# A change to a kernel

A Trainium2 kernel in raw Bass for eight cores. Each change is traced through the code before it is run; then its result is given, and at the end why.

## The inputs

From the reference program:

~~~python
kernel_name = 'mk_seq_preln_d1_jaxref_1024_64b1ea'
def setup_inputs(seed: int = 0):
    np.random.seed(seed)
    _w = jnp.asarray
    def _L0_attn_setup():
        import jax, jax.numpy as jnp
        import numpy as np
        N_IN = 1024
        KSIZE = 31
        PAD_L = 30
        HEADS = 16
        key = jax.random.key(seed)
        k1, k2 = jax.random.split(key)
        B, T, C = (2, 2048, N_IN)
        x = jax.random.normal(k1, (B, T, C), dtype=jnp.float32)
        w_lin = jax.random.normal(k2, (HEADS * KSIZE, C), dtype=jnp.float32) * (1.0 / np.sqrt(C))
        return {'x': x, 'w_lin': w_lin}
    _L0_attn_in = _L0_attn_setup()
    def _L0_ffn_setup():
        import jax, jax.numpy as jnp
        import numpy as np
        THRESH_FACTOR = 0.7
        def ternary_quantize(w):
            delta = THRESH_FACTOR * jnp.mean(jnp.abs(w))
            return jnp.where(w > delta, 1.0, jnp.where(w < -delta, -1.0, 0.0)).astype(w.dtype)
        key = jax.random.key(seed)
        k1, k2, k3 = jax.random.split(key, 3)
        B, S, D_IN, D_OUT = (8, 4096, 1024, 1024)
        inp = {'input': jax.random.normal(k1, (B, S, D_IN), dtype=jnp.float32), 'weight': jax.random.normal(k2, (D_OUT, D_IN), dtype=jnp.float32) * (1.0 / np.sqrt(D_IN)), 'alpha': jnp.ones((1,), dtype=jnp.float32), 'bias': jax.random.normal(k3, (D_OUT,), dtype=jnp.float32) * (1.0 / np.sqrt(D_IN))}
        return inp
    _L0_ffn_in = _L0_ffn_setup()
    _d = {
        "L0_attn_x": _L0_attn_in["x"],
        "L0_attn_w_lin": _L0_attn_in["w_lin"],
        "L0_ffn_weight": _L0_ffn_in["weight"],
        "L0_ffn_alpha": _L0_ffn_in["alpha"],
        "L0_ffn_bias": _L0_ffn_in["bias"],
    }
    _x0 = _d["L0_attn_x"]
    _d["L0_attn_x"] = jax.random.normal(jax.random.fold_in(jax.random.key(seed), 1), (4, 4096, 1024), dtype=_x0.dtype)
    del _x0
    return _d
~~~

## The kernel

This version passes the check below.

~~~python
import contextlib
import numpy as np
import concourse.bass as bass
import concourse.mybir as mybir
from concourse.bass_utils import run_bass_kernel_spmd
F32 = mybir.dt.float32
BF16 = mybir.dt.bfloat16
ALU = mybir.AluOpType
ACT = mybir.ActivationFunctionType
AX = mybir.AxisListType
NCORES = 8
T = 2048
C = 1024
H = 16
K = 31
R = 64
F = H * K
NT = T // 128
NC8 = C // 128
EPS = 1e-5
BROW = 128 * H
BWIN = 64 * H
SROW = BWIN + H
BOFF = 2 * H
NSTG = 2
LT = 1
LN = 2
LS = 3
LB = 3
LX = LB + 1
LA = LX + 1
LF = 7
NI = NT + LF
NX1 = 7
NBN = 3
NXT2 = LF - LX
NSM = 4
EPITCH = H
def build_nc():
    nc = bass.Bass("TRN2", target_bir_lowering=False)
    x_d = nc.dram_tensor("x", [T, C], F32, kind="ExternalInput")
    halo_d = nc.dram_tensor("halo", [32, C], F32, kind="ExternalInput")
    wl_d = nc.dram_tensor("wl", [128, NC8 * F], F32, kind="ExternalInput")
    wt_d = nc.dram_tensor("wt", [128, NC8 * C], F32, kind="ExternalInput")
    bias_d = nc.dram_tensor("bias", [1, C], F32, kind="ExternalInput")
    alpha_d = nc.dram_tensor("alpha", [1, 1], F32, kind="ExternalInput")
    out_d = nc.dram_tensor("out", [T, C], F32, kind="ExternalOutput")
    stage_d = nc.dram_tensor("stage", [NSTG * 128 * SROW + BOFF], BF16, kind="Internal")
    al = nc.alloc_sbuf_tensor
    xs = al("xs", [128, NT * C], F32)
    wtern_at = (nc.sbuf_base + 31) // 32 * 32
    wtern = al("wtern", [128, NC8 * C], BF16)
    wlf = nc.alloc_sbuf_tensor_at("wlf", [128, NC8 * F], F32, offset=wtern_at)
    wlb = al("wlb", [128, NC8 * F], BF16)
    biasb = al("biasb", [128, C], F32)
    xh = al("xh", [64, C], F32)
    ident = al("ident", [128, 128], BF16)
    xn = al("xn", [128, NX1 * C], BF16)
    xhs = al("xhs", [128, NX1 * C], BF16)
    xnT = al("xnT", [128, 2 * C], BF16)
    lg = al("lg", [128, 2 * F], F32)
    ex = al("ex", [128, 2 * K * EPITCH], F32)
    wn = al("wn", [128, 2 * F], BF16)
    zero = al("zero", [128, SROW - F], BF16)
    wtf = al("wtf", [128, NC8 * C], F32)
    bn_at = (nc.sbuf_base + 31) // 32 * 32
    bn = al("bn", [128, NBN * BROW], BF16)
    bnz = nc.alloc_sbuf_tensor_at("bnz", [128, NBN * BROW // 2], F32, offset=bn_at)
    bts = al("bts", [128, 2 * BROW], BF16)
    xn2 = al("xn2", [128, 2 * C], BF16)
    xn2T = al("xn2T", [128, NXT2 * C], BF16)
    onesf = al("onesf", [128, 128], F32)
    alphab = al("alphab", [128, 1], F32)
    nalpha = al("nalpha", [128, 1], F32)
    mhalf = al("mhalf", [128, 1], F32)
    st1 = al("st1", [128, (NT + 1) * 12], F32)
    st2 = al("st2", [128, NT * 12], F32)
    mv1 = al("mv1", [128, (NT + 1) * 2], F32)
    mv2 = al("mv2", [128, NT * 2], F32)
    ve1 = al("ve1", [128, NT + 1], F32)
    rs1 = al("rs1", [128, NT + 1], F32)
    nm1 = al("nm1", [128, NT + 1], F32)
    ve2 = al("ve2", [128, NT], F32)
    rp2 = al("rp2", [128, NT], F32)
    rs2 = al("rs2", [128, NT], F32)
    nm2 = al("nm2", [128, NT], F32)
    mx = al("mx", [128, NSM * H], F32)
    sums = al("sums", [128, NSM * H], F32)
    recs = al("recs", [128, NSM * H], F32)
    absp = al("absp", [128, 16], F32)
    dlt = al("dlt", [128, 2], F32)
    ps_t1 = nc.alloc_psum_tensor("ps_t1", [128, C], BF16)
    ps_t2 = nc.alloc_psum_tensor("ps_t2", [128, C], BF16)
    ps_wp = nc.alloc_psum_tensor("ps_wp", [128, 512], F32)
    ps_bt = nc.alloc_psum_tensor("ps_bt", [128, 1024], BF16)
    ps_pa = nc.alloc_psum_tensor("ps_pa", [128, C], F32)
    ps_ff = [nc.alloc_psum_tensor(f"ps_ff{i}", [128, 512], F32) for i in range(2)]
    stack = contextlib.ExitStack()
    def sem(name):
        return stack.enter_context(nc.semaphore(name))
    s_x = [sem(f"xl{i}") for i in range(NT)]
    s_halo = sem("halo")
    s_wl = [sem(f"wl{i}") for i in range(4)]
    s_wt = [sem(f"wt{i}") for i in range(4)]
    s_ba_ld = sem("bald")
    s_al_ld = sem("alld")
    s_prep = sem("prep")
    s_st = sem("st")
    s_mv1 = sem("mv1")
    s_ln1 = sem("ln1")
    s_n1h = sem("n1h")
    s_n1 = sem("n1")
    s_cast = sem("cast")
    s_casta = sem("casta")
    s_hs = [sem(f"hs{i}") for i in range(NX1)]
    s_t1 = sem("t1")
    s_te1 = sem("te1")
    s_wp = sem("wp")
    s_mx = sem("mx")
    s_sub = sem("sub")
    s_ex = sem("ex")
    s_sum = sem("sum")
    s_rec = sem("rec")
    s_mu = sem("mu")
    s_sw = [sem(f"sw{i}") for i in range(4)]
    s_rd = [sem(f"rd{i}") for i in range(NBN)]
    s_bt = sem("bt")
    s_ge = sem("ge")
    s_ag = sem("ag")
    s_x1 = sem("x1")
    s_st2 = sem("st2")
    s_mv2 = sem("mv2")
    s_ln2 = sem("ln2")
    s_n2 = sem("n2")
    s_ba = sem("ba")
    s_t2 = sem("t2")
    s_te2 = sem("te2")
    s_ff = sem("ff")
    s_out = sem("out")
    s_od = [sem(f"od{i}") for i in range(4)]
    s_absa = sem("absa")
    s_absv = sem("absv")
    s_abst = sem("abst")
    s_tot = sem("tot")
    s_dlt = sem("dlt")
    s_sg = sem("sg")
    s_tern = sem("tern")
    s_zd = sem("zd")
    s_zb = sem("zb")
    block = stack.enter_context(nc.Block())
    def xs_t(i, lo=0, n=C):
        return xs[:, i * C + lo:i * C + lo + n]
    def slot(t, i, n, size):
        s = i % n
        return t[:, s * size:(s + 1) * size]
    def hs_count(i):
        s, use = i % NX1, i // NX1
        return 32 * (use + 1) - (16 if s == 0 else 0)
    @block.sync
    def _(sync):
        sync.dma_start(xh[32:64, :], halo_d[:]).then_inc(s_halo, 16)
        def load_x(i):
            sync.dma_start(xs_t(i), x_d[i * 128:(i + 1) * 128, :]).then_inc(s_x[i], 16)
        load_x(0)
        load_x(1)
        for q in range(4):
            sync.dma_start(wlf[:, 2 * q * F:2 * (q + 1) * F],
                           wl_d[:, 2 * q * F:2 * (q + 1) * F]).then_inc(s_wl[q], 16)
        sync.dma_start(alphab[:], bass.AP(alpha_d, 0, [[0, 128], [1, 1]])).then_inc(s_al_ld, 16)
        load_x(2)
        def half_shift(i):
            sync.wait_ge(s_n1, i + 1)
            if i >= NX1:
                sync.wait_ge(s_ag, i - NX1 + 1)
            sync.dma_start(xhs[64:128, (i % NX1) * C:(i % NX1 + 1) * C],
                           xn[0:64, (i % NX1) * C:(i % NX1 + 1) * C]).then_inc(s_hs[i % NX1], 16)
            if i + 1 < NT:
                j = (i + 1) % NX1
                if i + 1 >= NX1:
                    sync.wait_ge(s_ag, i + 1 - NX1 + 1)
                sync.dma_start(xhs[0:64, j * C:(j + 1) * C],
                               xn[64:128, (i % NX1) * C:(i % NX1 + 1) * C]).then_inc(s_hs[j], 16)
        def stage_write(i):
            sync.wait_ge(s_mu, i + 1)
            if i == 0:
                sync.wait_ge(s_zd, 32)
            if i >= NSTG:
                j = i - NSTG
                sync.wait_ge(s_rd[j % NBN], 64 * (j // NBN + 1))
            sync.dma_start(bass.AP(stage_d, (i % NSTG) * 128 * SROW + BOFF, [[SROW, 128], [1, F]]),
                           wn[:, (i % 2) * F:(i % 2 + 1) * F]).then_inc(s_sw[i % 4], 16)
        def stage_read(i):
            sync.wait_ge(s_sw[i % 4], 16 * (i // 4 + 1))
            if i == 0:
                sync.wait_ge(s_zb, 2)
            if i >= NBN:
                sync.wait_ge(s_bt, 2 * (i - NBN) + 2)
            for j in range(4):
                at = (i % NBN) * BROW + 32 * (j % 2 + 1) * H
                sync.dma_start(bn[32 * j:32 * j + 32, at:at + BWIN],
                               bass.AP(stage_d, ((i % NSTG) * 128 + 32 * j) * SROW,
                                       [[BWIN, 32], [1, BWIN]])).then_inc(s_rd[i % NBN], 16)
        def store(i):
            sync.wait_ge(s_out, 2 * i + 2)
            sync.dma_start(out_d[i * 128:(i + 1) * 128, :], xs_t(i)).then_inc(s_od[i % 4], 16)
        sync.wait_ge(s_zb, 1)
        sync.dma_start(bass.AP(stage_d, BOFF + F, [[NSTG * SROW, 128], [SROW, NSTG], [1, SROW - F]]),
                       bass.AP(zero, 0, [[SROW - F, 128], [0, NSTG], [1, SROW - F]])).then_inc(s_zd, 16)
        sync.dma_start(bass.AP(stage_d, 0, [[BOFF, 1], [1, BOFF]]), zero[0:1, 0:BOFF]).then_inc(s_zd, 16)
        half_shift(0)
        half_shift(1)
        for n in range(NI):
            if n <= LF:
                if n + LN < NT:
                    half_shift(n + LN)
                if 0 <= n - 1 < NT:
                    stage_write(n - 1)
                if 0 <= n - 2 < NT:
                    stage_read(n - 2)
            else:
                if 0 <= n - 2 < NT:
                    stage_read(n - 2)
                if n + LN < NT:
                    half_shift(n + LN)
                if 0 <= n - 1 < NT:
                    stage_write(n - 1)
            if n >= 3 and n + 5 < NT:
                load_x(n + 5)
            if n == 4:
                sync.dma_start(biasb[:], bass.AP(bias_d, 0, [[0, 128], [1, C]])).then_inc(s_ba_ld, 16)
            if 0 <= n - LF < NT:
                store(n - LF)
        for q in range(4):
            sync.wait_ge(s_od[q], 16 * (NT // 4))
    @block.gpsimd
    def _(gpsimd):
        gpsimd.memset(zero[:], 0.0)
        gpsimd.drain().then_inc(s_zb, 1)
        gpsimd.memset(ident[:], 1.0)
        gpsimd.memset(mhalf[:], -0.5)
        gpsimd.memset(onesf[:], 1.0)
        gpsimd.drain()
        gpsimd.affine_select(ident[:], ident[:], [[-1, 128]], ALU.is_equal, 0.0, base=0,
                             channel_multiplier=1)
        gpsimd.memset(xhs[0:32, 0:C], 0.0)
        gpsimd.drain().then_inc(s_prep, 1)
        def ln1(k):
            p = slice(32, 64) if k == 0 else slice(0, 128)
            gpsimd.wait_ge(s_mv1, k + 1)
            gpsimd.tensor_scalar(ve1[p, k:k + 1], mv1[p, 2 * k + 1:2 * k + 2], EPS, None, ALU.add)
            gpsimd.drain()
            gpsimd.tensor_tensor(rs1[p, k:k + 1], ve1[p, k:k + 1], mhalf[p, :], ALU.pow)
            gpsimd.drain()
            gpsimd.tensor_scalar(nm1[p, k:k + 1], mv1[p, 2 * k:2 * k + 1], rs1[p, k:k + 1], -1.0,
                                 ALU.mult, ALU.mult).then_inc(s_ln1, 1)
        def ln2(i):
            gpsimd.wait_ge(s_mv2, i + 1)
            gpsimd.tensor_scalar(ve2[:, i:i + 1], mv2[:, 2 * i + 1:2 * i + 2], EPS, None, ALU.add)
            gpsimd.drain()
            gpsimd.tensor_tensor(rp2[:, i:i + 1], ve2[:, i:i + 1], mhalf[:], ALU.pow)
            gpsimd.drain()
            gpsimd.tensor_scalar(rs2[:, i:i + 1], rp2[:, i:i + 1], alphab[:, 0:1], None, ALU.mult)
            gpsimd.tensor_scalar(nm2[:, i:i + 1], mv2[:, 2 * i:2 * i + 1], rp2[:, i:i + 1],
                                 nalpha[:, 0:1], ALU.mult, ALU.mult).then_inc(s_ln2, 1)
        def weights_mul(i):
            gpsimd.wait_ge(s_rec, i + 1)
            if i >= 2:
                gpsimd.wait_ge(s_sw[(i - 2) % 4], 16 * ((i - 2) // 4 + 1))
            o, e = (i % 2) * F, (i % 2) * K * EPITCH
            gpsimd.tensor_tensor(
                bass.AP(wn, o, [[2 * F, 128], [H, K], [1, H]]),
                bass.AP(ex, e, [[2 * K * EPITCH, 128], [EPITCH, K], [1, H]]),
                bass.AP(recs, (i % NSM) * H, [[NSM * H, 128], [0, K], [1, H]]),
                ALU.mult).then_inc(s_mu, 1)
        def bias_add(i):
            gpsimd.wait_ge(s_n2, i + 1)
            if i == 0:
                gpsimd.wait_ge(s_ba_ld, 16)
            gpsimd.tensor_tensor(xs_t(i), xs_t(i), biasb[:], ALU.add).then_inc(s_ba, 1)
        ln1(0)
        gpsimd.drain()
        ln1(1)
        ln1(2)
        gpsimd.memset(bnz[:], 0.0)
        gpsimd.drain().then_inc(s_zb, 1)
        gpsimd.wait_ge(s_al_ld, 16)
        gpsimd.tensor_scalar(nalpha[:], alphab[:], -1.0, None, ALU.mult)
        gpsimd.drain()
        ln1(3)
        for n in range(NI):
            if 0 <= n - LA < NT:
                bias_add(n - LA)
            if 0 <= n - LX < NT:
                ln2(n - LX)
            if 0 <= n - 1 < NT:
                weights_mul(n - 1)
            if n + LS < NT:
                ln1(n + LS + 1)
        gpsimd.wait_ge(s_out, 2 * NT)
    @block.vector
    def _(vector):
        def stats1_in(k):
            if k == 0:
                return slice(32, 64), xh[32:64, 0:512], xh[32:64, 512:C]
            return slice(0, 128), xs_t(k - 1, 0, 512), xs_t(k - 1, 512, 512)
        def stats1_a(k):
            if k == 0:
                vector.wait_ge(s_halo, 16)
            else:
                vector.wait_ge(s_x[k - 1], 16)
            p, a, _ = stats1_in(k)
            vector.bn_stats(st1[p, 12 * k:12 * k + 6], a)
        def stats1_b(k):
            p, _, b = stats1_in(k)
            vector.bn_stats(st1[p, 12 * k + 6:12 * k + 12], b).then_inc(s_st, 1)
        def aggr1(k):
            p = stats1_in(k)[0]
            vector.wait_ge(s_st, k + 1)
            vector.bn_aggr(mv1[p, 2 * k:2 * k + 2], st1[p, 12 * k:12 * k + 12]).then_inc(s_mv1, 1)
        def residual(i):
            vector.wait_ge(s_ag, i + 1)
            vector.tensor_tensor(xs_t(i), ps_pa[:], xs_t(i), ALU.add).then_inc(s_x1, 1)
        def stats2(i):
            vector.wait_ge(s_x1, i + 1)
            vector.bn_stats(st2[:, 12 * i:12 * i + 6], xs_t(i, 0, 512))
            vector.bn_stats(st2[:, 12 * i + 6:12 * i + 12], xs_t(i, 512, 512)).then_inc(s_st2, 1)
        def aggr2(i):
            vector.wait_ge(s_st2, i + 1)
            vector.bn_aggr(mv2[:, 2 * i:2 * i + 2], st2[:, 12 * i:12 * i + 12]).then_inc(s_mv2, 1)
        def row_max(i):
            vector.wait_ge(s_wp, i + 1)
            vector.tensor_reduce(mx[:, (i % NSM) * H:(i % NSM + 1) * H].unsqueeze(2),
                                 bass.AP(ps_wp, 0, [[512, 128], [1, H], [H, K]]), AX.X, ALU.max,
                                 opt_input=False, opt_output=False).then_inc(s_mx, 1)
        def less_max(i):
            vector.wait_ge(s_mx, i + 1)
            if i >= 2:
                vector.wait_ge(s_ex, i - 1)
            vector.tensor_tensor(bass.AP(lg, (i % 2) * F, [[2 * F, 128], [H, K], [1, H]]),
                                 bass.AP(ps_wp, 0, [[512, 128], [H, K], [1, H]]),
                                 bass.AP(mx, (i % NSM) * H, [[NSM * H, 128], [0, K], [1, H]]),
                                 ALU.subtract).then_inc(s_sub, 1)
        def row_sums(i):
            vector.wait_ge(s_ex, i + 1)
            e = (i % 2) * K * EPITCH
            vector.tensor_reduce(sums[:, (i % NSM) * H:(i % NSM + 1) * H].unsqueeze(2),
                                 bass.AP(ex, e, [[2 * K * EPITCH, 128], [1, H], [EPITCH, K]]), AX.X, ALU.add,
                                 opt_input=False, opt_output=False).then_inc(s_sum, 1)
        def reciprocals(i):
            vector.wait_ge(s_sum, i + 1)
            vector.reciprocal(recs[:, (i % NSM) * H:(i % NSM + 1) * H], sums[:, (i % NSM) * H:(i % NSM + 1) * H]).then_inc(s_rec, 1)
        def out_half(i, hf):
            vector.wait_ge(s_ff, 2 * i + hf + 1)
            vector.wait_ge(s_ba, i + 1)
            vector.tensor_tensor(xs_t(i, 512 * hf, 512), ps_ff[hf][:], xs_t(i, 512 * hf, 512),
                                 ALU.add).then_inc(s_out, 1)
        for k in range(3):
            stats1_a(k)
            stats1_b(k)
            aggr1(k)
        for q in range(0, NC8, 2):
            vector.wait_ge(s_wl[q // 2], 16)
            vector.tensor_copy(wlb[:, q * F:(q + 1) * F], wlf[:, q * F:(q + 1) * F]).then_inc(s_cast, 1)
        stats1_a(3)
        stats1_b(3)
        aggr1(3)
        for n in range(NI):
            if 0 <= n - LX < NT:
                residual(n - LX)
            if 0 <= n - 1 < NT:
                row_sums(n - 1)
            if 0 <= n - LX < NT:
                stats2(n - LX)
            if 0 <= n - 1 < NT:
                reciprocals(n - 1)
            if 0 <= n - LX < NT:
                aggr2(n - LX)
            if n < NT:
                row_max(n)
            if n >= LX and n + LS < NT:
                stats1_a(n + LS + 1)
            if n < NT:
                less_max(n)
            if 0 <= n - LF < NT:
                out_half(n - LF, 0)
            if n < LX:
                stats1_a(n + LS + 1)
            if n + LS < NT:
                stats1_b(n + LS + 1)
            if 0 <= n - LF < NT:
                out_half(n - LF, 1)
            if n + LS < NT:
                aggr1(n + LS + 1)
            if 1 <= n <= 4:
                q = 2 * (n - 1)
                vector.wait_ge(s_wt[q // 2], 16)
                vector.tensor_reduce(absp[:, q:q + 1].unsqueeze(2), wtf[:, q * C:(q + 1) * C].unsqueeze(1),
                                     AX.X, ALU.add, apply_absolute_value=True).then_inc(s_absv, 1)
            if n == 4:
                vector.wait_ge(s_absv, 4)
                vector.wait_ge(s_absa, 4)
                vector.tensor_reduce(absp[:, 8:9].unsqueeze(2), absp[:, 0:8].unsqueeze(1), AX.X,
                                     ALU.add).then_inc(s_abst, 1)
                vector.wait_ge(s_tot, 1)
                vector.tensor_scalar(dlt[:, 0:1], ps_ff[0][:, 0:1], 0.7 / (C * C), None, ALU.mult).then_inc(s_dlt, 1)
            if n in (5, 6):
                for q in range(4 * (n - 5), 4 * (n - 5) + 4):
                    vector.wait_ge(s_sg, q + 1)
                    wt_q = wtern[:, q * C:(q + 1) * C]
                    vector.scalar_tensor_tensor(wt_q, wtf[:, q * C:(q + 1) * C], dlt[:, 0:1], wt_q,
                                                ALU.is_gt, ALU.min).then_inc(s_tern, 1)
    @block.scalar
    def _(scalar):
        def load_wt(q):
            scalar.dma_start(wtf[:, 2 * q * C:2 * (q + 1) * C],
                             wt_d[:, 2 * q * C:2 * (q + 1) * C]).then_inc(s_wt[q], 16)
        def load_x(i):
            scalar.dma_start(xs_t(i), x_d[i * 128:(i + 1) * 128, :]).then_inc(s_x[i], 16)
        def norm1(i):
            scalar.wait_ge(s_ln1, i + 2)
            if i >= NX1:
                scalar.wait_ge(s_ag, i - NX1 + 2)
            scalar.activation(slot(xn, i, NX1, C), xs_t(i), ACT.Identity, bias=nm1[:, i + 1:i + 2],
                              scale=rs1[:, i + 1:i + 2]).then_inc(s_n1, 1)
        def evac_t1(i):
            scalar.wait_ge(s_t1, i + 1)
            if i >= 2:
                scalar.wait_ge(s_wp, i - 1)
            scalar.copy(slot(xnT, i, 2, C), ps_t1[:]).then_inc(s_te1, 1)
        def exps(i):
            scalar.wait_ge(s_sub, i + 1)
            if i >= 2:
                scalar.wait_ge(s_mu, i - 1)
            o, e = (i % 2) * F, (i % 2) * K * EPITCH
            scalar.activation(bass.AP(ex, e, [[2 * K * EPITCH, 128], [EPITCH, K], [1, H]]),
                              bass.AP(lg, o, [[2 * F, 128], [H, K], [1, H]]), ACT.Exp).then_inc(s_ex, 1)
        def evac_band(i, g):
            scalar.wait_ge(s_bt, 2 * i + g + 1)
            if i >= 2 and g == 0:
                scalar.wait_ge(s_ag, i - 1)
            o = (i % 2) * BROW + g * 1024
            scalar.copy(bts[:, o:o + 1024], ps_bt[:]).then_inc(s_ge, 1)
        def norm2(i):
            scalar.wait_ge(s_ln2, i + 1)
            if i >= 2:
                scalar.wait_ge(s_t2, i - 1)
            scalar.activation(slot(xn2, i, 2, C), xs_t(i), ACT.Identity, bias=nm2[:, i:i + 1],
                              scale=rs2[:, i:i + 1]).then_inc(s_n2, 1)
        def evac_t2(i):
            scalar.wait_ge(s_t2, i + 1)
            if i >= NXT2:
                scalar.wait_ge(s_ff, 2 * (i - NXT2) + 2)
            scalar.copy(slot(xn2T, i, NXT2, C), ps_t2[:]).then_inc(s_te2, 1)
        scalar.wait_ge(s_ln1, 1)
        scalar.activation(xhs[32:64, 0:C], xh[32:64, :], ACT.Identity, bias=nm1[32:64, 0:1],
                          scale=rs1[32:64, 0:1]).then_inc(s_n1h, 1)
        norm1(0)
        evac_t1(0)
        norm1(1)
        for q in range(1, NC8, 2):
            scalar.wait_ge(s_wl[q // 2], 16)
            scalar.copy(wlb[:, q * F:(q + 1) * F], wlf[:, q * F:(q + 1) * F]).then_inc(s_casta, 1)
        load_x(3)
        load_wt(0)
        load_x(4)
        for n in range(NI):
            if n + LN < NT:
                norm1(n + LN)
            if 0 <= n - LB < NT:
                evac_band(n - LB, 0)
            if n + LT < NT:
                evac_t1(n + LT)
            if 0 <= n - LB < NT:
                evac_band(n - LB, 1)
            if 0 <= n - LX < NT:
                norm2(n - LX)
            if n < NT:
                exps(n)
            if 0 <= n - LX < NT:
                evac_t2(n - LX)
            if n < 3:
                load_wt(n + 1)
                load_x(n + 5)
            if 1 <= n <= 4:
                q = 2 * (n - 1) + 1
                scalar.wait_ge(s_wt[q // 2], 16)
                if q == 1:
                    scalar.wait_ge(s_cast, 4)
                    scalar.wait_ge(s_casta, 4)
                scalar.activation(wtern[:, q * C:(q + 1) * C], wtf[:, q * C:(q + 1) * C], ACT.Abs,
                                  accum_out=absp[:, q:q + 1]).then_inc(s_absa, 1)
            if n in (5, 6):
                scalar.wait_ge(s_dlt, 1)
                scalar.wait_ge(s_absa, 4)
                for q in range(4 * (n - 5), 4 * (n - 5) + 4):
                    scalar.activation(wtern[:, q * C:(q + 1) * C], wtf[:, q * C:(q + 1) * C], ACT.Sign,
                                      bias=dlt[:, 0:1]).then_inc(s_sg, 1)
    @block.tensor
    def _(tensor):
        tensor.wait_ge(s_prep, 1)
        def transposes1(i):
            tensor.wait_ge(s_n1, i + 1)
            if i >= 1:
                tensor.wait_ge(s_te1, i)
            src = slot(xn, i, NX1, C)
            for cc in range(NC8):
                mm = tensor.transpose(ps_t1[:, cc * 128:(cc + 1) * 128], src[:, cc * 128:(cc + 1) * 128],
                                      ident[:])
            mm.then_inc(s_t1, 1)
        def project(i):
            tensor.wait_ge(s_te1, i + 1)
            if i >= 1:
                tensor.wait_ge(s_sub, i)
            o = (i % 2) * C
            for cc in range(NC8):
                if i == 0:
                    tensor.wait_ge(s_casta if cc % 2 else s_cast, cc // 2 + 1)
                mm = tensor.matmul(ps_wp[:, 0:F], xnT[:, o + cc * 128:o + (cc + 1) * 128],
                                   wlb[:, cc * F:(cc + 1) * F], start=(cc == 0), stop=(cc == NC8 - 1))
            mm.then_inc(s_wp, 1)
        def band_transposes(i, g):
            if g == 0:
                tensor.wait_ge(s_rd[i % NBN], 64 * (i // NBN + 1))
            if 2 * i + g >= 1:
                tensor.wait_ge(s_ge, 2 * i + g)
            o = (i % NBN) * BROW
            for h in range(8):
                band = bass.AP(bn, o + 8 * g + h, [[NBN * BROW, 128], [H, 128]])
                mm = tensor.transpose(ps_bt[:, h * 128:(h + 1) * 128], band, ident[:])
            mm.then_inc(s_bt, 1)
        def aggregate(i):
            tensor.wait_ge(s_hs[i % NX1], hs_count(i))
            if i == 0:
                tensor.wait_ge(s_n1h, 1)
            if i >= 1:
                tensor.wait_ge(s_x1, i)
            o = (i % 2) * BROW
            cur, half = slot(xn, i, NX1, C), slot(xhs, i, NX1, C)
            for h in range(H):
                if h % 8 == 0:
                    tensor.wait_ge(s_ge, 2 * i + h // 8 + 1)
                for hf, src in ((0, half), (1, cur)):
                    q = o + h * 128 + 64 * hf
                    mm = tensor.matmul(ps_pa[64 * hf:64 * hf + 64, h * R:(h + 1) * R], bts[:, q:q + 64],
                                       src[:, h * R:(h + 1) * R], start=True, stop=True)
            mm.then_inc(s_ag, 1)
        def transposes2(i):
            tensor.wait_ge(s_n2, i + 1)
            if i >= 1:
                tensor.wait_ge(s_te2, i)
            src = slot(xn2, i, 2, C)
            for cc in range(NC8):
                mm = tensor.transpose(ps_t2[:, cc * 128:(cc + 1) * 128], src[:, cc * 128:(cc + 1) * 128],
                                      ident[:])
            mm.then_inc(s_t2, 1)
        def feed_forward(i, hf):
            if hf == 0:
                tensor.wait_ge(s_te2, i + 1)
            if i >= 1:
                tensor.wait_ge(s_out, 2 * (i - 1) + hf + 1)
            o = (i % NXT2) * C
            for cc in range(NC8):
                if i == 0 and hf == 0:
                    tensor.wait_ge(s_tern, cc + 1)
                mm = tensor.matmul(ps_ff[hf][:], xn2T[:, o + cc * 128:o + (cc + 1) * 128],
                                   wtern[:, cc * C + 512 * hf:cc * C + 512 * hf + 512],
                                   start=(cc == 0), stop=(cc == NC8 - 1))
            mm.then_inc(s_ff, 1)
        transposes1(0)
        for n in range(NI):
            if n < NT:
                project(n)
            if 0 <= n - LB < NT:
                band_transposes(n - LB, 0)
            if n + LT < NT:
                transposes1(n + LT)
            if 0 <= n - LF < NT:
                feed_forward(n - LF, 0)
            if 0 <= n - LB < NT:
                band_transposes(n - LB, 1)
            if 0 <= n - LF < NT:
                feed_forward(n - LF, 1)
            if 0 <= n - LB < NT:
                aggregate(n - LB)
            if 0 <= n - LX < NT:
                transposes2(n - LX)
            if n == 4:
                tensor.wait_ge(s_abst, 1)
                tensor.matmul(ps_ff[0][:, 0:1], onesf[:], absp[:, 8:9], start=True, stop=True).then_inc(s_tot, 1)
    stack.close()
    return nc
def make_inputs(x, wl, wf, al_, bi):
    x = np.asarray(x, dtype=np.float32)
    wl = np.asarray(wl, dtype=np.float32)
    wf = np.asarray(wf, dtype=np.float32)
    wl = wl.reshape(H, K, C).transpose(1, 0, 2).reshape(F, C)
    wlp = np.ascontiguousarray(wl.T.reshape(NC8, 128, F).transpose(1, 0, 2).reshape(128, NC8 * F))
    wtp = np.ascontiguousarray(wf.T.reshape(NC8, 128, C).transpose(1, 0, 2).reshape(128, NC8 * C))
    al_ = np.asarray(al_, dtype=np.float32).reshape(1, 1)
    bi = np.asarray(bi, dtype=np.float32).reshape(1, C)
    in_maps = []
    for c in range(NCORES):
        seq, half = c // 2, c % 2
        xs_ = np.ascontiguousarray(x[seq, half * T:(half + 1) * T])
        if half == 0:
            haloa = np.zeros((32, C), dtype=np.float32)
        else:
            haloa = np.ascontiguousarray(x[seq, half * T - 32:half * T])
        in_maps.append({"x": xs_, "halo": haloa, "wl": wlp, "wt": wtp, "bias": bi, "alpha": al_})
    return in_maps
def kernel(L0_attn_x, L0_attn_w_lin, L0_ffn_weight, L0_ffn_alpha, L0_ffn_bias):
    in_maps = make_inputs(L0_attn_x, L0_attn_w_lin, L0_ffn_weight, L0_ffn_alpha, L0_ffn_bias)
    nc = build_nc()
    res = run_bass_kernel_spmd(nc, in_maps, core_ids=list(range(NCORES)))
    out = np.empty((4, 4096, C), dtype=np.float32)
    for c in range(NCORES):
        seq, half = c // 2, c % 2
        out[seq, half * T:(half + 1) * T] = res.results[c]["out"]
    return out
~~~

## The check

Each version is built for the chip and then run in the instruction-level simulator with its race detector on. The run must end, and the outputs must be finite and agree with the reference within bounds. A version can fail by a data race, a semaphore race, a deadlock, NaN or inf, wrong values, a read of memory that it has not written, or a refusal by the build. The simulator fills memory that was never written with NaN and refuses most reads of bytes that still belong to an earlier tile. The race detector takes semaphore waits and drains, with what follows from them, as order. Queue order serves between TensorE's matmuls and transposes, except in the row-tile case below; on another engine it does not order a compute instruction's write after an earlier compute instruction's read, whatever the distance. It also counts as data races, when nothing orders them, two engines on one PSUM bank and 32-partition quadrant, reads included; two matmuls from different row tiles of one tiling mode into one bank and quadrant; and two Pool instructions in which different Q7 cores both read or both write the same 16 partitions, the cores being counted from each operand's start partition. A wait on an engine's compute instruction covers its earlier compute instructions. Most reads of SBUF or PSUM bytes last written under another tensor's name are refused, padding included.

## Change 1, to the kernel above

~~~diff
--- before.py
+++ after.py
@@ -34,6 +34,7 @@
 NX1 = 7
 NBN = 3
 NXT2 = LF - LX
+WTD = 512
 NSM = 4
 EPITCH = H
 def build_nc():
@@ -41,7 +42,7 @@
     x_d = nc.dram_tensor("x", [T, C], F32, kind="ExternalInput")
     halo_d = nc.dram_tensor("halo", [32, C], F32, kind="ExternalInput")
     wl_d = nc.dram_tensor("wl", [128, NC8 * F], F32, kind="ExternalInput")
-    wt_d = nc.dram_tensor("wt", [128, NC8 * C], F32, kind="ExternalInput")
+    wt_d = nc.dram_tensor("wt", [4 * 2 * C // WTD, 128, WTD], F32, kind="ExternalInput")
     bias_d = nc.dram_tensor("bias", [1, C], F32, kind="ExternalInput")
     alpha_d = nc.dram_tensor("alpha", [1, 1], F32, kind="ExternalInput")
     out_d = nc.dram_tensor("out", [T, C], F32, kind="ExternalOutput")
@@ -158,16 +159,22 @@
         return 32 * (use + 1) - (16 if s == 0 else 0)
     @block.sync
     def _(sync):
-        sync.dma_start(xh[32:64, :], halo_d[:]).then_inc(s_halo, 16)
+        def load_halo():
+            sync.dma_start(xh[32:64, :], halo_d[:]).then_inc(s_halo, 16)
         def load_x(i):
             sync.dma_start(xs_t(i), x_d[i * 128:(i + 1) * 128, :]).then_inc(s_x[i], 16)
-        load_x(0)
-        load_x(1)
-        for q in range(4):
+        def load_wl(q):
             sync.dma_start(wlf[:, 2 * q * F:2 * (q + 1) * F],
                            wl_d[:, 2 * q * F:2 * (q + 1) * F]).then_inc(s_wl[q], 16)
-        sync.dma_start(alphab[:], bass.AP(alpha_d, 0, [[0, 128], [1, 1]])).then_inc(s_al_ld, 16)
-        load_x(2)
+        def load_alpha():
+            sync.dma_start(alphab[:], bass.AP(alpha_d, 0, [[0, 128], [1, 1]])).then_inc(s_al_ld, 16)
+        def load_bias():
+            sync.dma_start(biasb[:], bass.AP(bias_d, 0, [[0, 128], [1, C]])).then_inc(s_ba_ld, 16)
+        def clear_stage():
+            sync.wait_ge(s_zb, 1)
+            sync.dma_start(bass.AP(stage_d, BOFF + F, [[NSTG * SROW, 128], [SROW, NSTG], [1, SROW - F]]),
+                           bass.AP(zero, 0, [[SROW - F, 128], [0, NSTG], [1, SROW - F]])).then_inc(s_zd, 16)
+            sync.dma_start(bass.AP(stage_d, 0, [[BOFF, 1], [1, BOFF]]), zero[0:1, 0:BOFF]).then_inc(s_zd, 16)
         def half_shift(i):
             sync.wait_ge(s_n1, i + 1)
             if i >= NX1:
@@ -203,10 +210,16 @@
         def store(i):
             sync.wait_ge(s_out, 2 * i + 2)
             sync.dma_start(out_d[i * 128:(i + 1) * 128, :], xs_t(i)).then_inc(s_od[i % 4], 16)
-        sync.wait_ge(s_zb, 1)
-        sync.dma_start(bass.AP(stage_d, BOFF + F, [[NSTG * SROW, 128], [SROW, NSTG], [1, SROW - F]]),
-                       bass.AP(zero, 0, [[SROW - F, 128], [0, NSTG], [1, SROW - F]])).then_inc(s_zd, 16)
-        sync.dma_start(bass.AP(stage_d, 0, [[BOFF, 1], [1, BOFF]]), zero[0:1, 0:BOFF]).then_inc(s_zd, 16)
+        load_halo()
+        load_x(0)
+        load_x(1)
+        for q in range(4):
+            load_wl(q)
+        load_alpha()
+        load_x(2)
+        load_x(3)
+        load_x(4)
+        clear_stage()
         half_shift(0)
         half_shift(1)
         for n in range(NI):
@@ -224,10 +237,10 @@
                     half_shift(n + LN)
                 if 0 <= n - 1 < NT:
                     stage_write(n - 1)
-            if n >= 3 and n + 5 < NT:
+            if n >= 0 and n + 5 < NT:
                 load_x(n + 5)
             if n == 4:
-                sync.dma_start(biasb[:], bass.AP(bias_d, 0, [[0, 128], [1, C]])).then_inc(s_ba_ld, 16)
+                load_bias()
             if 0 <= n - LF < NT:
                 store(n - LF)
         for q in range(4):
@@ -253,6 +266,8 @@
             gpsimd.drain()
             gpsimd.tensor_scalar(nm1[p, k:k + 1], mv1[p, 2 * k:2 * k + 1], rs1[p, k:k + 1], -1.0,
                                  ALU.mult, ALU.mult).then_inc(s_ln1, 1)
+            if k == 0:
+                gpsimd.drain()
         def ln2(i):
             gpsimd.wait_ge(s_mv2, i + 1)
             gpsimd.tensor_scalar(ve2[:, i:i + 1], mv2[:, 2 * i + 1:2 * i + 2], EPS, None, ALU.add)
@@ -277,15 +292,18 @@
             if i == 0:
                 gpsimd.wait_ge(s_ba_ld, 16)
             gpsimd.tensor_tensor(xs_t(i), xs_t(i), biasb[:], ALU.add).then_inc(s_ba, 1)
+        def clear_bands():
+            gpsimd.memset(bnz[:], 0.0)
+            gpsimd.drain().then_inc(s_zb, 1)
+        def negate_alpha():
+            gpsimd.wait_ge(s_al_ld, 16)
+            gpsimd.tensor_scalar(nalpha[:], alphab[:], -1.0, None, ALU.mult)
+            gpsimd.drain()
         ln1(0)
-        gpsimd.drain()
         ln1(1)
         ln1(2)
-        gpsimd.memset(bnz[:], 0.0)
-        gpsimd.drain().then_inc(s_zb, 1)
-        gpsimd.wait_ge(s_al_ld, 16)
-        gpsimd.tensor_scalar(nalpha[:], alphab[:], -1.0, None, ALU.mult)
-        gpsimd.drain()
+        clear_bands()
+        negate_alpha()
         ln1(3)
         for n in range(NI):
             if 0 <= n - LA < NT:
@@ -303,15 +321,13 @@
             if k == 0:
                 return slice(32, 64), xh[32:64, 0:512], xh[32:64, 512:C]
             return slice(0, 128), xs_t(k - 1, 0, 512), xs_t(k - 1, 512, 512)
-        def stats1_a(k):
+        def stats1(k):
             if k == 0:
                 vector.wait_ge(s_halo, 16)
             else:
                 vector.wait_ge(s_x[k - 1], 16)
-            p, a, _ = stats1_in(k)
+            p, a, b = stats1_in(k)
             vector.bn_stats(st1[p, 12 * k:12 * k + 6], a)
-        def stats1_b(k):
-            p, _, b = stats1_in(k)
             vector.bn_stats(st1[p, 12 * k + 6:12 * k + 12], b).then_inc(s_st, 1)
         def aggr1(k):
             p = stats1_in(k)[0]
@@ -354,15 +370,32 @@
             vector.wait_ge(s_ba, i + 1)
             vector.tensor_tensor(xs_t(i, 512 * hf, 512), ps_ff[hf][:], xs_t(i, 512 * hf, 512),
                                  ALU.add).then_inc(s_out, 1)
+        def cast(q):
+            vector.wait_ge(s_wl[q // 2], 16)
+            vector.tensor_copy(wlb[:, q * F:(q + 1) * F], wlf[:, q * F:(q + 1) * F]).then_inc(s_cast, 1)
+        def abs_sum(q):
+            vector.wait_ge(s_wt[q // 2], 16)
+            vector.tensor_reduce(absp[:, q:q + 1].unsqueeze(2), wtf[:, q * C:(q + 1) * C].unsqueeze(1),
+                                 AX.X, ALU.add, apply_absolute_value=True).then_inc(s_absv, 1)
+        def abs_total():
+            vector.wait_ge(s_absv, 4)
+            vector.wait_ge(s_absa, 4)
+            vector.tensor_reduce(absp[:, 8:9].unsqueeze(2), absp[:, 0:8].unsqueeze(1), AX.X,
+                                 ALU.add).then_inc(s_abst, 1)
+        def delta():
+            vector.wait_ge(s_tot, 1)
+            vector.tensor_scalar(dlt[:, 0:1], ps_ff[0][:, 0:1], 0.7 / (C * C), None, ALU.mult).then_inc(s_dlt, 1)
+        def ternary(q):
+            vector.wait_ge(s_sg, q + 1)
+            wt_q = wtern[:, q * C:(q + 1) * C]
+            vector.scalar_tensor_tensor(wt_q, wtf[:, q * C:(q + 1) * C], dlt[:, 0:1], wt_q,
+                                        ALU.is_gt, ALU.min).then_inc(s_tern, 1)
         for k in range(3):
-            stats1_a(k)
-            stats1_b(k)
+            stats1(k)
             aggr1(k)
         for q in range(0, NC8, 2):
-            vector.wait_ge(s_wl[q // 2], 16)
-            vector.tensor_copy(wlb[:, q * F:(q + 1) * F], wlf[:, q * F:(q + 1) * F]).then_inc(s_cast, 1)
-        stats1_a(3)
-        stats1_b(3)
+            cast(q)
+        stats1(3)
         aggr1(3)
         for n in range(NI):
             if 0 <= n - LX < NT:
@@ -377,45 +410,26 @@
                 aggr2(n - LX)
             if n < NT:
                 row_max(n)
-            if n >= LX and n + LS < NT:
-                stats1_a(n + LS + 1)
             if n < NT:
                 less_max(n)
             if 0 <= n - LF < NT:
                 out_half(n - LF, 0)
-            if n < LX:
-                stats1_a(n + LS + 1)
             if n + LS < NT:
-                stats1_b(n + LS + 1)
+                stats1(n + LS + 1)
             if 0 <= n - LF < NT:
                 out_half(n - LF, 1)
             if n + LS < NT:
                 aggr1(n + LS + 1)
             if 1 <= n <= 4:
-                q = 2 * (n - 1)
-                vector.wait_ge(s_wt[q // 2], 16)
-                vector.tensor_reduce(absp[:, q:q + 1].unsqueeze(2), wtf[:, q * C:(q + 1) * C].unsqueeze(1),
-                                     AX.X, ALU.add, apply_absolute_value=True).then_inc(s_absv, 1)
+                abs_sum(2 * (n - 1))
             if n == 4:
-                vector.wait_ge(s_absv, 4)
-                vector.wait_ge(s_absa, 4)
-                vector.tensor_reduce(absp[:, 8:9].unsqueeze(2), absp[:, 0:8].unsqueeze(1), AX.X,
-                                     ALU.add).then_inc(s_abst, 1)
-                vector.wait_ge(s_tot, 1)
-                vector.tensor_scalar(dlt[:, 0:1], ps_ff[0][:, 0:1], 0.7 / (C * C), None, ALU.mult).then_inc(s_dlt, 1)
+                abs_total()
+                delta()
             if n in (5, 6):
                 for q in range(4 * (n - 5), 4 * (n - 5) + 4):
-                    vector.wait_ge(s_sg, q + 1)
-                    wt_q = wtern[:, q * C:(q + 1) * C]
-                    vector.scalar_tensor_tensor(wt_q, wtf[:, q * C:(q + 1) * C], dlt[:, 0:1], wt_q,
-                                                ALU.is_gt, ALU.min).then_inc(s_tern, 1)
+                    ternary(q)
     @block.scalar
     def _(scalar):
-        def load_wt(q):
-            scalar.dma_start(wtf[:, 2 * q * C:2 * (q + 1) * C],
-                             wt_d[:, 2 * q * C:2 * (q + 1) * C]).then_inc(s_wt[q], 16)
-        def load_x(i):
-            scalar.dma_start(xs_t(i), x_d[i * 128:(i + 1) * 128, :]).then_inc(s_x[i], 16)
         def norm1(i):
             scalar.wait_ge(s_ln1, i + 2)
             if i >= NX1:
@@ -451,18 +465,37 @@
             if i >= NXT2:
                 scalar.wait_ge(s_ff, 2 * (i - NXT2) + 2)
             scalar.copy(slot(xn2T, i, NXT2, C), ps_t2[:]).then_inc(s_te2, 1)
-        scalar.wait_ge(s_ln1, 1)
-        scalar.activation(xhs[32:64, 0:C], xh[32:64, :], ACT.Identity, bias=nm1[32:64, 0:1],
-                          scale=rs1[32:64, 0:1]).then_inc(s_n1h, 1)
+        def norm_halo():
+            scalar.wait_ge(s_ln1, 1)
+            scalar.activation(xhs[32:64, 0:C], xh[32:64, :], ACT.Identity, bias=nm1[32:64, 0:1],
+                              scale=rs1[32:64, 0:1]).then_inc(s_n1h, 1)
+        def cast(q):
+            scalar.wait_ge(s_wl[q // 2], 16)
+            scalar.copy(wlb[:, q * F:(q + 1) * F], wlf[:, q * F:(q + 1) * F]).then_inc(s_casta, 1)
+        def abs_sum(q):
+            scalar.wait_ge(s_wt[q // 2], 16)
+            if q == 1:
+                scalar.wait_ge(s_cast, 4)
+                scalar.wait_ge(s_casta, 4)
+            scalar.activation(wtern[:, q * C:(q + 1) * C], wtf[:, q * C:(q + 1) * C], ACT.Abs,
+                              accum_out=absp[:, q:q + 1]).then_inc(s_absa, 1)
+        def sign(q):
+            if q == 0:
+                scalar.wait_ge(s_dlt, 1)
+                scalar.wait_ge(s_absa, 4)
+            scalar.activation(wtern[:, q * C:(q + 1) * C], wtf[:, q * C:(q + 1) * C], ACT.Sign,
+                              bias=dlt[:, 0:1]).then_inc(s_sg, 1)
+        def load_wt(q):
+            scalar.dma_start(bass.AP(wtf, 2 * q * C, [[NC8 * C, 128], [WTD, 2 * C // WTD], [1, WTD]]),
+                             bass.AP(wt_d, q * 128 * 2 * C, [[WTD, 128], [128 * WTD, 2 * C // WTD], [1, WTD]])).then_inc(s_wt[q], 16)
+        norm_halo()
+        for q in range(4):
+            load_wt(q)
         norm1(0)
         evac_t1(0)
         norm1(1)
         for q in range(1, NC8, 2):
-            scalar.wait_ge(s_wl[q // 2], 16)
-            scalar.copy(wlb[:, q * F:(q + 1) * F], wlf[:, q * F:(q + 1) * F]).then_inc(s_casta, 1)
-        load_x(3)
-        load_wt(0)
-        load_x(4)
+            cast(q)
         for n in range(NI):
             if n + LN < NT:
                 norm1(n + LN)
@@ -478,23 +511,11 @@
                 exps(n)
             if 0 <= n - LX < NT:
                 evac_t2(n - LX)
-            if n < 3:
-                load_wt(n + 1)
-                load_x(n + 5)
             if 1 <= n <= 4:
-                q = 2 * (n - 1) + 1
-                scalar.wait_ge(s_wt[q // 2], 16)
-                if q == 1:
-                    scalar.wait_ge(s_cast, 4)
-                    scalar.wait_ge(s_casta, 4)
-                scalar.activation(wtern[:, q * C:(q + 1) * C], wtf[:, q * C:(q + 1) * C], ACT.Abs,
-                                  accum_out=absp[:, q:q + 1]).then_inc(s_absa, 1)
+                abs_sum(2 * (n - 1) + 1)
             if n in (5, 6):
-                scalar.wait_ge(s_dlt, 1)
-                scalar.wait_ge(s_absa, 4)
                 for q in range(4 * (n - 5), 4 * (n - 5) + 4):
-                    scalar.activation(wtern[:, q * C:(q + 1) * C], wtf[:, q * C:(q + 1) * C], ACT.Sign,
-                                      bias=dlt[:, 0:1]).then_inc(s_sg, 1)
+                    sign(q)
     @block.tensor
     def _(tensor):
         tensor.wait_ge(s_prep, 1)
@@ -566,6 +587,9 @@
                                    wtern[:, cc * C + 512 * hf:cc * C + 512 * hf + 512],
                                    start=(cc == 0), stop=(cc == NC8 - 1))
             mm.then_inc(s_ff, 1)
+        def abs_across():
+            tensor.wait_ge(s_abst, 1)
+            tensor.matmul(ps_ff[0][:, 0:1], onesf[:], absp[:, 8:9], start=True, stop=True).then_inc(s_tot, 1)
         transposes1(0)
         for n in range(NI):
             if n < NT:
@@ -585,8 +609,7 @@
             if 0 <= n - LX < NT:
                 transposes2(n - LX)
             if n == 4:
-                tensor.wait_ge(s_abst, 1)
-                tensor.matmul(ps_ff[0][:, 0:1], onesf[:], absp[:, 8:9], start=True, stop=True).then_inc(s_tot, 1)
+                abs_across()
     stack.close()
     return nc
 def make_inputs(x, wl, wf, al_, bi):
@@ -595,7 +618,7 @@
     wf = np.asarray(wf, dtype=np.float32)
     wl = wl.reshape(H, K, C).transpose(1, 0, 2).reshape(F, C)
     wlp = np.ascontiguousarray(wl.T.reshape(NC8, 128, F).transpose(1, 0, 2).reshape(128, NC8 * F))
-    wtp = np.ascontiguousarray(wf.T.reshape(NC8, 128, C).transpose(1, 0, 2).reshape(128, NC8 * C))
+    wtp = np.ascontiguousarray(wf.T.reshape(NC8, 128, C // WTD, WTD).transpose(0, 2, 1, 3).reshape(-1, 128, WTD))
     al_ = np.asarray(al_, dtype=np.float32).reshape(1, 1)
     bi = np.asarray(bi, dtype=np.float32).reshape(1, C)
     in_maps = []
~~~

### Trace

1. The diff in order.
   - `WTD = 512` is added, and `wt_d` becomes `[16, 128, 512]`.
   - Sync: loads and the stage clear become functions. `load_x(3)` and `load_x(4)` come before the loop, and `n >= 3` becomes `n >= 0` for `load_x(n + 5)`.
   - Pool: the drain after `ln1(0)` moves inside it. The `bnz` clear and `nalpha` become functions.
   - Vector: `stats1_a` and `stats1_b` merge, now after `out_half(.., 0)`. Casts, absolute sums, delta and ternary become functions.
   - Scalar: its `load_x` calls go. `load_wt` gets new patterns, and all four calls follow `norm_halo`. `sign(q)` waits only at q = 0.
   - Tensor: `abs_across` is wrapped. Host: `wtp` is laid out anew.

2. Does the new weight layout put the same value in each `wtf` byte? The host does `wf.T.reshape(NC8, 128, C // WTD, WTD).transpose(0, 2, 1, 3).reshape(-1, 128, WTD)`, with shapes [8,128,2,512], then [8,2,128,512], then [16,128,512]. Block b holds chunk cc = b // 2 and column half b % 2. `load_wt(q)` starts the source at `q * 128 * 2 * C` = 262144q. A block is 65536 elements, so that is block 4q.
   - The source pattern `[[512,128],[65536,4],[1,512]]` takes partition p of blocks 4q to 4q+3.
   - The destination starts at 2048q, with pattern `[[8192,128],[512,4],[1,512]]`.
   - For q = 0, k = 3: block 3 is cc 1, half 1, and the destination column is 1536 = 1024 + 512.
   - For q = 3, k = 3: block 15 is cc 7, half 1, ending at source element 16·65536 and column 8192.

   Every place equals the old `cc*1024 + o`, and both ends stay inside the tensors.

3. Is the new DMA legal? The SBUF side has partitions in dim 0 with step 8192, exactly one row, and the later dims stay inside the row. The Trainium skill's SBUF page asks just that of a compute engine's operand. Runs are 2 KiB, 512 per transfer, or 32 per engine at k = 16, far below 65,535. Source and destination have the same counts 128, 4, 512.

4. Can the earlier weight loads overwrite something? `wtf` is allocated by `al` at its own place; the aliases are `wlf` with `wtern` and `bnz` with `bn`. Nothing writes `wtf` but these four DMAs, on disjoint columns. Readers are vector `abs_sum` and scalar `abs_sum`, each waiting `s_wt[q // 2]` at 16 for q = 0..7, and later `ternary` and `sign`, which follow `s_sg` and `s_dlt`. Each `s_wt` gets one increment of 16, so no wait can be met by another transfer.

5. Are all sixteen x tiles loaded exactly once? Before the loop there are 0, 1, 2, 3, 4. In the loop n = 0 gives 5, n = 5 gives 10, and n = 10 gives 15; n = 11 fails `n + 5 < NT`. The scalar loads of 3 to 7 are gone. Each `s_x[i]` has one increment. `xs` has NT slots, so no tile is reused.

6. Could moving tiles 5 to 7 behind sync's blocking calls close a cycle? Vector iteration n waits for x[n+3] in `stats1(n + LS + 1)`.
   - n = 0 and n = 1 need x[3] and x[4], issued before `clear_stage`. x[5], needed at n = 2, is issued in sync iteration 0 after `half_shift(2)`. That waits `s_n1` >= 3, from `norm1(2)`, which waits `s_ln1` >= 4, from `ln1(3)` and the preloop `stats1(3)`. `clear_stage` waits only for Pool's first memset.
   - n = 3 needs x[6], issued in sync iteration 1 after `half_shift(3)` and `stage_write(0)`. `norm1(3)` needs `ln1(4)`, whose aggregate runs in vector iteration 0. `s_mu` >= 1 needs `reciprocals(0)` in vector iteration 1. Both precede n = 3.
   - n = 4 needs x[7], issued in iteration 2 after `stage_read(0)`, which waits for its stage write and `s_zb` >= 2. Pool reaches the second `s_zb` after `ln1(2)`.
   - Generally, tile n+3 is issued in sync iteration n-2. That sits behind `half_shift(n)`, `stage_write(n-3)` and `stage_read(n-4)`. For n = 10, `half_shift(10)` waits `s_ag` >= 5, so `aggregate(4)`, tensor iteration 7, which wants `s_x1` >= 4 from vector iteration 7. `norm1(10)` needs `aggr1(11)`, vector iteration 7. `stage_write(7)` needs vector iteration 8. `stage_read(6)` waits `s_bt` >= 8, tensor iteration 6.

   All lie before vector iteration 10, and x[15] at n = 12 has the same margins. No cycle.

7. Does merging the stats move an ordering? For n >= 5 the first `bn_stats` now comes after `less_max` and `out_half(n-7, 0)`. The second half and its `s_st` increment were already after that point, so `s_mv1` depends on nothing new. `less_max` now directly follows `row_max`, but carries `wait_ge(s_mx, i + 1)`. The two `bn_stats` write columns 12k..12k+5 and 12k+6..12k+11, and `aggr1` waits `s_st` >= k+1, whose increment is on the later one.

8. Does `sign` lose a wait? In `n in (5, 6)` q runs 0..3, then 4..7; `s_dlt` and `s_absa` were waited for at both n, now at q = 0 only. Neither semaphore is cleared, `s_dlt` ends at 1 and `s_absa` at 4, and the waits stay earlier in the same queue. Thus q = 4 is covered for the rewrite of `wtern` and the read of `dlt`.

9. Does the `wlf` alias remain guarded? The first scalar write to `wtern` is q = 1, with waits on `s_cast` and `s_casta` at 4, so all eight reads of `wlf` have finished. Later odd q follow in the queue, and `sign` rewrites every chunk before `ternary` reads it after `s_sg` >= q+1.

10. Pool: `ln1(0)` still drains after `nm1`, as the last statement when k = 0; then come `ln1(1)`, `ln1(2)`, the clear with its `s_zb`, and alpha. The instruction sequence is the same. In the tensor block, `abs_across` keeps the `s_abst` wait and the bank, while `feed_forward(0, 0)` comes at n = 7 behind the `s_tern` waits that follow `delta`'s read. The new helper names collide with nothing used inside their blocks.

11. Forecast: the riskiest new access is the blocked `wtf` load; its index arithmetic agrees in step 2 and its `s_wt[q]` wait of 16 guards each read. The second risk, sync's later x loads, closes by the iteration margins in step 6. No fault was found, so a pass is expected.

Verdict before the run: it passes the check (chance of passing: 95 in 100).

### Result

The version passed the check.

## Why change 1 passed

A near version deadlocked:

~~~text
DeadlockException: Deadlock detected!
simulate(): machine quiescent with 5 timeline(s) still parked — deadlock:
  Core 0: SP waits for DVE, DVE waits for SP.
  Core 0: SP is stuck at I-105 (EventSemaphore, just before kernel.py:167): tern (Sem187) is 0 and must be >= 1. DVE I-761 (TensorScalarPtr, kernel.py:395) would add 1, but comes 9 instructions after I-752, where DVE is stuck; 7 more instructions would add to it.
  Core 0: DVE is stuck at I-752 (EventSemaphore, just before kernel.py:332): xl8 (Sem108) is 0 and must be >= 16. SP I-106 (DMACopy, kernel.py:167) would add 16, but comes 1 instruction after I-105, where SP is stuck.
[cut]
~~~

From that version to this one (the hunks that bear on the fault; 12 others are left out):

~~~diff
--- before.py
+++ after.py
@@ -63,4 +64,5 @@
     wn = al("wn", [128, 2 * F], BF16)
     zero = al("zero", [128, SROW - F], BF16)
+    wtf = al("wtf", [128, NC8 * C], F32)
     bn_at = (nc.sbuf_base + 31) // 32 * 32
     bn = al("bn", [128, NBN * BROW], BF16)
@@ -150,6 +152,4 @@
     def xs_t(i, lo=0, n=C):
         return xs[:, i * C + lo:i * C + lo + n]
-    def wtf(q, n=1):
-        return xs[:, (8 + q) * C:(8 + q + n) * C]
     def slot(t, i, n, size):
         s = i % n
@@ -163,13 +163,8 @@
             sync.dma_start(xh[32:64, :], halo_d[:]).then_inc(s_halo, 16)
         def load_x(i):
-            if i >= NT - NC8:
-                sync.wait_ge(s_tern, i - (NT - NC8) + 1)
             sync.dma_start(xs_t(i), x_d[i * 128:(i + 1) * 128, :]).then_inc(s_x[i], 16)
         def load_wl(q):
             sync.dma_start(wlf[:, 2 * q * F:2 * (q + 1) * F],
                            wl_d[:, 2 * q * F:2 * (q + 1) * F]).then_inc(s_wl[q], 16)
-        def load_wt(q):
-            sync.dma_start(wtf(2 * q, 2),
-                           wt_d[:, 2 * q * C:2 * (q + 1) * C]).then_inc(s_wt[q], 16)
         def load_alpha():
             sync.dma_start(alphab[:], bass.AP(alpha_d, 0, [[0, 128], [1, 1]])).then_inc(s_al_ld, 16)
@@ -417,14 +411,10 @@
             if n < NT:
                 row_max(n)
-            if n >= LX and n + LS < NT:
-                stats1_a(n + LS + 1)
             if n < NT:
                 less_max(n)
             if 0 <= n - LF < NT:
                 out_half(n - LF, 0)
-            if n < LX:
-                stats1_a(n + LS + 1)
             if n + LS < NT:
-                stats1_b(n + LS + 1)
+                stats1(n + LS + 1)
             if 0 <= n - LF < NT:
                 out_half(n - LF, 1)
~~~

It holds because no wait ahead of an x load on the `sync` queue needs a vector instruction at or behind the one that waits for that load. The place where it could most easily have broken is the x loads, now all on `sync`. `load_x` issues its DMA with no wait of its own. `wtf = al("wtf", [128, NC8 * C], F32)` is memory apart from `xs`, so an x load has no weight reader to wait for. The waits ahead of it in the queue need only vector iterations before the one that waits for the load.

The near version put `wtf` in tiles 8 to 15 of `xs`. Its `load_x` therefore carried `sync.wait_ge(s_tern, i - (NT - NC8) + 1)`. For i = 8 that asks `s_tern` for 1.

Vector reaches `stats1_a(9)`, which waits `s_x[8]`, in iteration 5; `ternary(0)` comes later in that same iteration. The message shows exactly this: SP stuck on `tern`, DVE stuck on `xl8`, the `tern` increment 9 instructions past DVE's stop. Moving the statistics to after `less_max` would not break this cycle, as `ternary` still comes later. The separate buffer and the absent wait do.

The rule comes from the code and the message: a queue blocked at a wait issues nothing behind it.

On a chip. No chip run of this version is shown, and a pass in the simulator leaves that open.

The trace in hindsight. The forecast was right. Step 6 decided it: the vector and sync margins recount correctly, n = 10 included (`s_ag` >= 5, `s_x1` >= 4, `s_bt` >= 8). It leaves `store(0)` out of the list ahead of `load_x(13)`; that waits for `out_half(0, 1)` in vector iteration 7, three before iteration 10.

Step 7 is false in "For n >= 5": the old condition was `n >= LX` with LX = 4, so the move starts at n = 4. Its conclusion stands, since the `s_st` increment kept its place.

The pass settles, for the simulator, the layout of step 2 and the absence of a cycle. No step rested on left-out lines.

To carry over. When loads move to another queue or a buffer is shared, list every wait ahead of each load in its queue and check that each is met by instructions before the first consumer of that load. A wait met only behind that consumer on the same engine is a deadlock.
